# A change to a kernel

A Trainium2 kernel in raw Bass. Each change is traced through the code before it is run; then its result is given, and at the end why.

## The inputs

From the reference program:

~~~python
kernel_name = 'mk_seq_postln_d1_jaxref_r4_5dc73c'
_drawn_inputs = setup_inputs
def setup_inputs(seed: int=0):
    np.random.seed(seed)
    _w = jnp.asarray
    def _L0_attn_setup():
        import jax, jax.numpy as jnp
        import numpy as np
        B, L, D = (8, 1024, 256)
        key = jax.random.key(seed)
        k1, k2, k3, k4, k5 = jax.random.split(key, 5)
        s = 1.0 / np.sqrt(D)
        return {'x': jax.random.normal(k1, (B, L, D), dtype=jnp.float32), 'Wg': jax.random.uniform(k2, (1, D), dtype=jnp.float32, minval=-s, maxval=s), 'bg': jax.random.uniform(k3, (1,), dtype=jnp.float32, minval=-s, maxval=s), 'Wout': jax.random.uniform(k4, (D, D), dtype=jnp.float32, minval=-s, maxval=s), 'bout': jax.random.uniform(k5, (D,), dtype=jnp.float32, minval=-s, maxval=s)}
    _L0_attn_in = _L0_attn_setup()
    def _L0_ffn_setup():
        import jax, jax.numpy as jnp
        import numpy as np
        DIM = 256
        def _reference_tuple_inner(x, W_r, W_k, W_v, mu_r, mu_k):
            B, T, C = x.shape
            x_prev = jnp.concatenate([jnp.zeros((B, 1, C), x.dtype), x[:, :-1, :]], axis=1)
            xr = mu_r * x + (1.0 - mu_r) * x_prev
            xk = mu_k * x + (1.0 - mu_k) * x_prev
            r = jax.nn.sigmoid(jnp.einsum('btc,dc->btd', xr, W_r))
            k = jnp.einsum('btc,dc->btd', xk, W_k)
            k_act = jnp.square(jax.nn.relu(k))
            out = r * jnp.einsum('btc,dc->btd', k_act, W_v)
            new_state = x[:, -1, :]
            return (out, new_state)
        key = jax.random.key(seed)
        ks = jax.random.split(key, 6)
        B, T, C = (8, 512, DIM)
        x = jax.random.normal(ks[0], (B, T, C), dtype=jnp.float32)
        s = 1.0 / np.sqrt(C)
        W_r = jax.random.uniform(ks[1], (C, C), jnp.float32, -s, s)
        W_k = jax.random.uniform(ks[2], (C, C), jnp.float32, -s, s)
        W_v = jax.random.uniform(ks[3], (C, C), jnp.float32, -s, s)
        mu_r = jax.random.uniform(ks[4], (C,), jnp.float32)
        mu_k = jax.random.uniform(ks[5], (C,), jnp.float32)
        return {'x': x, 'W_r': W_r, 'W_k': W_k, 'W_v': W_v, 'mu_r': mu_r, 'mu_k': mu_k}
    _L0_ffn_in = _L0_ffn_setup()
    _d = {'L0_attn_x': _L0_attn_in['x'], 'L0_attn_Wg': _L0_attn_in['Wg'], 'L0_attn_bg': _L0_attn_in['bg'], 'L0_attn_Wout': _L0_attn_in['Wout'], 'L0_attn_bout': _L0_attn_in['bout'], 'L0_ffn_W_r': _L0_ffn_in['W_r'], 'L0_ffn_W_k': _L0_ffn_in['W_k'], 'L0_ffn_W_v': _L0_ffn_in['W_v'], 'L0_ffn_mu_r': _L0_ffn_in['mu_r'], 'L0_ffn_mu_k': _L0_ffn_in['mu_k']}
    _x0 = _d['L0_attn_x']
    _d['L0_attn_x'] = jax.random.normal(jax.random.fold_in(jax.random.key(seed), 1), (2, 2048, 256), dtype=_x0.dtype)
    del _x0
    return _d
def setup_inputs(seed=0):
    import zlib
    import numpy as np
    out = dict(_drawn_inputs(seed))
    spreads = {}
    factors = {'L0_ffn_W_r': 3.084, 'L0_ffn_mu_r': 6.452}
    for name, (base, spread) in spreads.items():
        noise = np.random.default_rng([zlib.crc32(name.encode()), seed]).standard_normal(out[name].shape)
        drawn = base * np.exp(spread * noise) if base else spread * noise
        out[name] = jnp.asarray(drawn.astype(out[name].dtype))
    for name, factor in factors.items():
        out[name] = (out[name] * factor).astype(out[name].dtype)
    return out
~~~

## The kernel

This version passes the check below. Lines that stand in the diff are not repeated here, as marked.

~~~python
from contextlib import ExitStack
import concourse.bass as bass
from concourse import mybir
P = 128
GROUP = 512
TILES = GROUP // P
ALU = mybir.AluOpType
ACT = mybir.ActivationFunctionType
F32 = mybir.dt.float32
# ... lines 10 to 16 stand in the diff
    def after(self, n=1):
        return Step(self.j + (self.b + n) // 2, (self.b + n) % 2)
    def count(self, each=1, part=None):
        return (self.j * 2 + self.b) * each + (each if part is None else part)
def build(nc, x, Wg, bg, WoutT, bout, WrT, WkT, WvT, mus, out):
    B, T, C = x.shape
    HALVES = C // P
    STEPS = B * T // GROUP
    assert B == 2 and C == 2 * P and T % GROUP == 0 and STEPS >= 6
    x_steps = x.rearrange("b (j k p) c -> b j p k c", p=P, k=TILES)
    out_steps = out.rearrange("b (j k p) c -> b j p k c", p=P, k=TILES)
    def rows(w):
        return w.rearrange("(h p) n -> p h n", p=P)
    with ExitStack() as ctx:
        def sb(name, shape, dtype=F32):
            return ctx.enter_context(nc.sbuf_tensor(name, shape, dtype))
        def psum(name, shape):
            return ctx.enter_context(nc.psum_tensor(name, shape, F32))
        def sem(name):
            return ctx.enter_context(nc.semaphore(name))
        wout = sb("wout", [P, HALVES, C])
        wk = sb("wk", [P, HALVES, C])
        wr = sb("wr", [P, HALVES, C])
        wv = sb("wv", [P, HALVES, C])
# ... lines 41 to 46 stand in the diff
        bout_parts = sb("bout_parts", [P, C], F32R)
        bout_hi = sb("bout_hi", [P, C], F32R)
        ones = sb("ones", [P, P], F32R)
        bg_col = sb("bg_col", [P, 1])
        mu = sb("mu", [P, 2, HALVES])
        one_minus_mu = sb("one_minus_mu", [P, 2, HALVES])
        ident = sb("ident", [P, P])
        minus_half = sb("minus_half", [P, TILES])
        minus_one = sb("minus_one", [P, TILES])
        eps = sb("eps", [P, TILES])
        settled_pool = sb("settled_pool", [P, 1])
        settled_dve = sb("settled_dve", [P, 1])
        x_tok = [sb(f"x_tok{b}", [P, TILES, C]) for b in range(2)]
        gated_x = [sb(f"gated_x{b}", [P, TILES, C]) for b in range(2)]
        gate = [sb(f"gate{b}", [P, 3, TILES]) for b in range(2)]
        decay = [sb(f"decay{b}", [P, GROUP]) for b in range(2)]
# ... lines 63 to 76 stand in the diff
        k_act = sb("k_act", [P, HALVES, GROUP])
        k_hi = sb("k_hi", [P, HALVES, GROUP], F32R)
        k_lo = sb("k_lo", [P, HALVES, GROUP], F32R)
        r_gate = sb("r_gate", [P, TILES, C])
        rv = sb("rv", [P, TILES, C])
        pair_yT_r = [psum(f"pair_yT_r{h}", [P, GROUP]) for h in range(2)]
        pair_gx_attn = [psum(f"pair_gx_attn{h}", [P, GROUP]) for h in range(2)]
# ... lines 84 to 90 stand in the diff
        s_mu = sem("s_mu")
        s_wk = sem("s_wk")
        s_wr = sem("s_wr")
        s_wv = sem("s_wv")
        s_ident = sem("s_ident")
        s_const = sem("s_const")
        s_zeros = sem("s_zeros")
        s_omm = sem("s_omm")
        s_bias_zero = sem("s_bias_zero")
        s_bias_hi = sem("s_bias_hi")
# ... lines 101 to 106 stand in the diff
        s_gate = sem("s_gate")
        s_one_minus = sem("s_one_minus")
        s_gx = sem("s_gx")
        s_decay_t = sem("s_decay_t")
        s_gx_t = sem("s_gx_t")
        s_decay = sem("s_decay")
        s_scan = sem("s_scan")
        s_hidden_hi = sem("s_hidden_hi")
        s_hidden_lo = sem("s_hidden_lo")
        s_attn = sem("s_attn")
        s_z1 = sem("s_z1")
        s_st1 = sem("s_st1")
        s_mom1 = sem("s_mom1")
        s_ln1 = sem("s_ln1")
        s_y = sem("s_y")
        s_yT = sem("s_yT")
        s_carry = sem("s_carry")
# ... lines 124 to 129 stand in the diff
        s_k_hi = sem("s_k_hi")
        s_k_lo = sem("s_k_lo")
        s_r = sem("s_r")
        s_sig = sem("s_sig")
        s_v = sem("s_v")
        s_rv = sem("s_rv")
        s_z2 = sem("s_z2")
        s_st2 = sem("s_st2")
# ... lines 138 to 143 stand in the diff
        def all_steps(engine, body):
            body(Step(0, 0), STEPS - 1)
            with engine.Fori(0, STEPS // 2 - 2) as i:
                body(Step(i, 1), 3)
# ... lines 148 to 153 stand in the diff
            return t[:, 2 * h:2 * h + 2, :].rearrange("p k c -> p (k c)")
        block = ctx.enter_context(nc.Block())
        @block.sync
        def _(sp):
            def load(step):
                if not starts(step, 2):
                    sp.wait_ge(s_dot, step.after(-2).count())
                    sp.wait_ge(s_gx, step.after(-2).count())
                    sp.wait_ge(s_z1, step.after(-2).count(2))
                sp.dma_start(x_tok[step.b][:, :, :], x_steps[step.b, step.j]).then_inc(s_x[step.b], 16)
            def store(step):
                sp.wait_ge(s_out, step.count())
                sp.dma_start(out_steps[step.b, step.j], out_tok[step.b][:, :, :]).then_inc(s_stored[step.b], 16)
            def body(step, to_come):
                if to_come >= 3:
                    load(step.after(3))
                if not starts(step, 1):
# ... lines 171 to 186 stand in the diff
            gp.memset(ident[:, :], 0.0).then_inc(s_const, 1)
            pool.wait_ge(s_const, 1)
            gp.affine_select(out=ident[:, :], in_=ident[:, :], compare_op=ALU.not_equal, fill=1.0, base=0,
                             pattern=[[-1, P]], channel_multiplier=1).then_inc(s_ident, 1)
# ... lines 191 to 196 stand in the diff
                    gp.tensor_tensor(hidden_lo[step.b][:, h, :], hidden[step.b][:, h, :], hidden_hi[step.b][:, h, :].bitcast(F32),
                                     ALU.subtract).then_inc(s_hidden_lo, 1)
            def scale_and_offset(n, s_small, s_moments, step):
                pool.wait_ge(s_moments, step.count())
                gp.tensor_tensor(norm[:, n, 0, :], moments[:, n, :, 1], eps[:, :], ALU.add).then_inc(s_small, 1)
                gp.tensor_tensor(norm[:, n, 1, :], moments[:, n, :, 0], minus_one[:, :], ALU.mult).then_inc(s_small, 1)
                pool.wait_ge(s_small, step.count(4, 2))
                gp.tensor_tensor(norm[:, n, 2, :], norm[:, n, 0, :], minus_half[:, :], ALU.pow).then_inc(s_small, 1)
# ... lines 205 to 225 stand in the diff
                    split_hidden(step.after(2))
# ... lines 227 to 255 stand in the diff
                if not starts(step, 2):
                    act.wait_ge(s_decay_t, step.after(-2).count())
                    act.wait_ge(s_gx_t, step.after(-2).count(2))
                sc.activation(gate[b][:, 1, :], gate[b][:, 0, :], ACT.Sigmoid, bias=bg_col[:, 0:1]).then_inc(s_gate, 1)
                act.wait_ge(s_gate, step.count())
                sc.activation(gate[b][:, 2, :], gate[b][:, 1, :], ACT.Identity, scale=-1.0, bias=1.0).then_inc(s_one_minus, 1)
                for k in range(TILES):
                    last = sc.activation(gated_x[b][:, k, :], x_tok[b][:, k, :], ACT.Copy, scale=gate[b][:, 1, k:k + 1])
                last.then_inc(s_gx, 1)
            def copy_decay(step):
                b = step.b
                act.wait_ge(s_decay_t, step.count())
# ... lines 268 to 274 stand in the diff
                    act.wait_ge(s_mix_r, step.after(-2).count(2))
                sc.activation(w[:, :, :, 0:1], w[:, :, :, GROUP:GROUP + 1], ACT.Copy).then_inc(s_carry, 1)
                act.wait_ge(s_carry, step.count())
# ... lines 278 to 286 stand in the diff
                    sc.activation(hidden_hi[step.b][:, h, :], hidden[step.b][:, h, :], ACT.Copy).then_inc(s_hidden_hi, 1)
            def norm1(step):
                act.wait_ge(s_ln1, step.count(4))
                for k in range(TILES):
                    sc.activation(y_tok[step.b][:, k, :], z1[:, k, :], ACT.Identity, scale=norm[:, 0, 2, k:k + 1],
                                  bias=norm[:, 0, 3, k:k + 1]).then_inc(s_y, 1)
            def relu_squared(step, h):
                act.wait_ge(s_k, step.count(2, h + 1))
                sc.activation(relu_k[:, h, :], pair_k_v[h][:, :], ACT.Relu).then_inc(s_relu, 1)
                act.wait_ge(s_relu, step.count(2, h + 1))
                sc.activation(k_act[:, h, :], relu_k[:, h, :], ACT.Square).then_inc(s_kact, 1)
                act.wait_ge(s_kact, step.count(2, h + 1))
                sc.activation(k_hi[:, h, :], k_act[:, h, :], ACT.Copy).then_inc(s_k_hi, 1)
            def r_sigmoid(step):
                for h in range(2):
# ... lines 302 to 308 stand in the diff
                if to_come >= 2:
                    copy_decay(step.after(2))
# ... lines 311 to 334 stand in the diff
            def gate_dot(step):
                b = step.b
                if not starts(step, 1):
                    dve.wait_ge(s_x[b], (step.j + b) * 16)
# ... lines 339 to 346 stand in the diff
                last.then_inc(s_dot, 1)
            def scan(step):
                b = step.b
                dve.wait_ge(s_decay, step.count())
                if not starts(step, 2):
                    dve.wait_ge(s_scan, step.after(-2).count(2))
                    dve.wait_ge(s_hidden_hi, step.after(-2).count(2))
                    dve.wait_ge(s_hidden_lo, step.after(-2).count(2))
                for h in range(HALVES):
                    dve.wait_ge(s_gx_t, step.count(2, h + 1))
                    v.tensor_tensor_scan(hidden[b][:, h, :], decay[b][:, :], pair_gx_attn[h][:, :],
                                         hidden[b][:, h, GROUP - 1:GROUP], ALU.mult, ALU.add).then_inc(s_scan, 1)
            def tile_stats(n, z, s_ready, s_st, s_mom, step):
                for k in range(TILES):
                    if k % 2 == 0:
                        dve.wait_ge(s_ready, step.count(2, k // 2 + 1))
                    last = v.bn_stats(stats[:, n, k, :], z[:, k, :])
                last.then_inc(s_st, 1)
                dve.wait_ge(s_st, step.count())
                v.tensor_copy(settled_dve[:, :], stats[:, n, 0, 0:1])
                for k in range(TILES):
                    last = v.bn_aggr(moments[:, n, k, :], stats[:, n, k, :])
                last.then_inc(s_mom, 1)
            def residual1(step, banks=pair_gx_attn):
                for h in range(2):
                    dve.wait_ge(s_attn, step.count(2, h + 1))
                    v.tensor_tensor(pair(z1, h), banks[h][:, :], pair(x_tok[step.b], h), ALU.add).then_inc(s_z1, 1)
# ... lines 374 to 384 stand in the diff
                for h in range(2):
# ... lines 386 to 396 stand in the diff
                if to_come >= 2:
# ... lines 398 to 404 stand in the diff
            for b in range(2):
                v.memset(hidden[b][:, :, GROUP - 1:GROUP], 0.0).then_inc(s_zeros, 1)
                v.memset(shifted[b][:, :, :, GROUP:GROUP + 1], 0.0).then_inc(s_zeros, 1)
            dve.wait_ge(s_gate_w, 32)
            gate_dot(Step(0, 0))
            gate_dot(Step(0, 1))
            dve.wait_ge(s_mu, 16)
            v.tensor_scalar(one_minus_mu[:, :, :], mu[:, :, :], -1.0, 1.0, ALU.mult, ALU.add).then_inc(s_omm, 1)
            dve.wait_ge(s_bout, 16 * 2)
            dve.wait_ge(s_bias_zero, 2)
            v.tensor_copy(bout_parts[0:1, :], bout_row[0:1, :]).then_inc(s_bias, 1)
            v.tensor_copy(bout_hi[LO_ROW:LO_ROW + 1, :], bout_row[LO_ROW:LO_ROW + 1, :]).then_inc(s_bias_hi, 1)
            dve.wait_ge(s_bias_hi, 1)
# ... lines 418 to 429 stand in the diff
            def transpose_gated(step):
                b = step.b
                pe.wait_ge(s_one_minus, step.count())
                if not starts(step, 2):
                    pe.wait_ge(s_decay, step.after(-2).count())
                for k in range(TILES):
                    last = t.transpose(decay_ps[b][:, k * P:(k + 1) * P],
                                       gate[b][:, 2, k:k + 1].to_broadcast([P, P]), ident[:, :])
                last.then_inc(s_decay_t, 1)
                pe.wait_ge(s_gx, step.count())
                if not starts(step, 2):
                    pe.wait_ge(s_z1, step.after(-1).count(2))
                if not starts(step, 1) and starts(step, 2):
                    pe.wait_ge(s_scan, 2)
                for h in range(HALVES):
                    for k in range(TILES):
                        last = t.transpose(pair_gx_attn[h][:, k * P:(k + 1) * P],
                                           gated_x[b][:, k, h * P:(h + 1) * P], ident[:, :])
                    last.then_inc(s_gx_t, 1)
            def token_product(banks, lhs, w, s_done):
                for h in range(2):
                    for k in (2 * h, 2 * h + 1):
                        for c in range(HALVES):
                            last = t.matmul(banks[h][:, (k % 2) * C:(k % 2 + 1) * C], lhs[:, c, k * P:(k + 1) * P],
                                            w[:, c, :], start=(c == 0), stop=(c == HALVES - 1))
                    last.then_inc(s_done, 1)
            def split_token_product(banks, x_hi, x_lo, w_hi, w_lo, s_done, bias=False):
                for h in range(2):
                    for k in (2 * h, 2 * h + 1):
                        columns = banks[h][:, (k % 2) * C:(k % 2 + 1) * C]
                        if bias:
                            t.matmul(columns, ones[:, :], bout_parts[:, :], start=True, stop=False)
                        for n, (x_part, w_part, c) in enumerate(
                                [(x, w, c) for c in range(HALVES) for x, w in ((x_lo, w_hi), (x_hi, w_lo), (x_hi, w_hi))]):
                            last = t.matmul(columns, x_part[:, c, k * P:(k + 1) * P], w_part[:, c, :],
                                            start=(n == 0 and not bias), stop=(n == 3 * HALVES - 1))
                    last.then_inc(s_done, 1)
            def attn(step, banks=pair_gx_attn):
# ... lines 468 to 520 stand in the diff
    import numpy as np
    import concourse.bacc as bacc
    from concourse.bass_utils import run_bass_kernel_spmd
    nc = bacc.Bacc("TRN2", target_bir_lowering=False, num_devices=1)
    arrays = {
        "x": L0_attn_x, "Wg": L0_attn_Wg, "bg": L0_attn_bg, "WoutT": np.transpose(L0_attn_Wout), "bout": L0_attn_bout,
        "WrT": np.transpose(L0_ffn_W_r), "WkT": np.transpose(L0_ffn_W_k), "WvT": np.transpose(L0_ffn_W_v),
        "mus": np.transpose(np.stack([L0_ffn_mu_k, L0_ffn_mu_r]).reshape(2, -1, P), (2, 0, 1)),
    }
    arrays = {n: np.ascontiguousarray(a) for n, a in arrays.items()}
    ins = [nc.dram_tensor(n, a.shape, mybir.dt.from_np(a.dtype), kind="ExternalInput").ap() for n, a in arrays.items()]
    out = nc.dram_tensor("out", arrays["x"].shape, F32, kind="ExternalOutput").ap()
    build(nc, *ins, out)
    ran = run_bass_kernel_spmd(nc, [arrays], core_ids=[0])
    return ran.results[0]["out"]
~~~

## The check

Each version is built for the chip and then run in the instruction-level simulator with its race detector on. The run must end, and the outputs must be finite and agree with the reference within bounds. A version can fail by a data race, a semaphore race, a deadlock, NaN or inf, wrong values, a read of memory that it has not written, or a refusal by the build. The simulator fills memory that was never written with NaN and refuses most reads of bytes that still belong to an earlier tile.

## Change 1, to the kernel above

~~~diff
--- before.py
+++ after.py
@@ -10,7 +10,7 @@
 F32R = mybir.dt.float32r
 EPS = 1e-5
 LO_ROW = 32
-WARM_UP = 16
+WARM_UP = (12, 4, 14)
 class Step:
     def __init__(self, j, b):
         self.j, self.b = j, b
@@ -41,6 +41,8 @@
         wg_rows = sb("wg_rows", [P, C])
         wout_hi = sb("wout_hi", [P, HALVES, C], F32R)
         wout_lo = sb("wout_lo", [P, HALVES, C], F32R)
+        wk_hi = sb("wk_hi", [P, HALVES, C], F32R)
+        wk_lo = sb("wk_lo", [P, HALVES, C], F32R)
         wv_hi = sb("wv_hi", [P, HALVES, C], F32R)
         wv_lo = sb("wv_lo", [P, HALVES, C], F32R)
         bout_row = sb("bout_row", [P, C])
@@ -63,14 +65,16 @@
         hidden = [sb(f"hidden{b}", [P, HALVES, GROUP]) for b in range(2)]
         y_tok = [sb(f"y_tok{b}", [P, TILES, C]) for b in range(2)]
         shifted = [sb(f"shifted{b}", [P, 2, HALVES, GROUP + 1]) for b in range(2)]
+        z2 = [sb(f"z2_{b}", [P, TILES, C]) for b in range(2)]
         out_tok = [sb(f"out_tok{b}", [P, TILES, C]) for b in range(2)]
         dot_terms = sb("dot_terms", [P, 2, TILES, C])
         z1 = sb("z1", [P, TILES, C])
-        z2 = sb("z2", [P, TILES, C])
         stats = sb("stats", [P, 2, TILES, 6])
         moments = sb("moments", [P, 2, TILES, 2])
         norm = sb("norm", [P, 2, 4, TILES])
         mixed = sb("mixed", [P, 2, HALVES, GROUP])
+        mixed_hi = sb("mixed_hi", [P, HALVES, GROUP], F32R)
+        mixed_lo = sb("mixed_lo", [P, HALVES, GROUP], F32R)
         hidden_hi = [sb(f"hidden_hi{b}", [P, HALVES, GROUP], F32R) for b in range(2)]
         hidden_lo = [sb(f"hidden_lo{b}", [P, HALVES, GROUP], F32R) for b in range(2)]
         relu_k = sb("relu_k", [P, HALVES, GROUP])
@@ -84,7 +88,7 @@
         pair_k_v = [psum(f"pair_k_v{h}", [P, GROUP]) for h in range(2)]
         decay_ps = [psum(f"decay_ps{b}", [P, GROUP]) for b in range(2)]
         s_x = [sem(f"s_x{b}") for b in range(2)]
-        s_x_first = [sem(f"s_x_first{k}") for k in range(TILES)]
+        s_x_first = [sem(f"s_x_first{h}") for h in range(2)]
         s_gate_w = sem("s_gate_w")
         s_bout = sem("s_bout")
         s_wout = sem("s_wout")
@@ -101,6 +105,8 @@
         s_bias = sem("s_bias")
         s_wout_hi = sem("s_wout_hi")
         s_wout_lo = sem("s_wout_lo")
+        s_wk_hi = sem("s_wk_hi")
+        s_wk_lo = sem("s_wk_lo")
         s_wv_hi = sem("s_wv_hi")
         s_wv_lo = sem("s_wv_lo")
         s_dot = sem("s_dot")
@@ -124,6 +130,8 @@
         s_shift = sem("s_shift")
         s_mix_k = sem("s_mix_k")
         s_mix_r = sem("s_mix_r")
+        s_mixed_hi = sem("s_mixed_hi")
+        s_mixed_lo = sem("s_mixed_lo")
         s_k = sem("s_k")
         s_relu = sem("s_relu")
         s_kact = sem("s_kact")
@@ -138,6 +146,9 @@
         s_mom2 = sem("s_mom2")
         s_ln2 = sem("s_ln2")
         s_out = sem("s_out")
+        s_last_act = sem("s_last_act")
+        s_last_dve = sem("s_last_dve")
+        s_last_stored = [sem(f"s_last_stored{h}") for h in range(2)]
         s_stored = [sem(f"s_stored{b}") for b in range(2)]
         def starts(step, before):
             return isinstance(step.j, int) and 2 * step.j + step.b < before
@@ -148,6 +159,9 @@
                 body(Step(i, 1).after(1), 3)
             for n in range(STEPS - 3, STEPS):
                 body(Step(n // 2, n % 2), STEPS - 1 - n)
+        LAST = Step(STEPS // 2 - 1, 1)
+        def y_banks(to_come):
+            return pair_yT_r if to_come else pair_gx_attn
         def flat(t):
             return t[:, :, :].rearrange("p k c -> p (k c)")
         def pair(t, h):
@@ -171,16 +185,21 @@
                     store(step.after(-1))
             for b in range(2):
                 sp.sem_inc(s_stored[b], 16)
-            for k in range(TILES):
-                sp.dma_start(x_tok[0][:, k, :], x_steps[0, 0][:, k, :]).then_inc(s_x_first[k], 16)
+            for h in range(2):
+                sp.dma_start(x_tok[0][:, 2 * h:2 * h + 2, :], x_steps[0, 0][:, 2 * h:2 * h + 2, :]).then_inc(s_x_first[h], 16)
+            sp.dma_start(wout[:, :, :], rows(WoutT)).then_inc(s_wout, 16)
             load(Step(0, 1))
             sp.dma_start(wk[:, :, :], rows(WkT)).then_inc(s_wk, 16)
             sp.dma_start(wv[:, :, :], rows(WvT)).then_inc(s_wv, 16)
+            sp.dma_start(wr[:, :, :], rows(WrT)).then_inc(s_wr, 16)
             load(Step(1, 0))
             all_steps(sp, body)
-            store(Step(STEPS // 2 - 1, 1))
-            for b in range(2):
-                sp.wait_ge(s_stored[b], 16 * (STEPS // 2 + 1))
+            sp.wait_ge(s_last_dve, 1)
+            sp.dma_start(out_steps[LAST.b, LAST.j][:, 2:4, :], out_tok[LAST.b][:, 2:4, :]).then_inc(s_last_stored[1], 16)
+            sp.wait_ge(s_stored[0], 16 * (STEPS // 2 + 1))
+            sp.wait_ge(s_stored[1], 16 * (STEPS // 2))
+            for h in range(2):
+                sp.wait_ge(s_last_stored[h], 16)
         @block.gpsimd
         def _(pool):
             gp = nc.gpsimd
@@ -191,6 +210,11 @@
             for tile, value in ((minus_half, -0.5), (minus_one, -1.0), (eps, EPS)):
                 gp.memset(tile[:, :], value).then_inc(s_const, 1)
             pool.wait_ge(s_const, 4)
+            def split_mixed(step):
+                for h in range(HALVES):
+                    pool.wait_ge(s_mixed_hi, step.count(2, h + 1))
+                    gp.tensor_tensor(mixed_lo[:, h, :], mixed[:, 0, h, :], mixed_hi[:, h, :].bitcast(F32),
+                                     ALU.subtract).then_inc(s_mixed_lo, 1)
             def split_hidden(step):
                 for h in range(HALVES):
                     pool.wait_ge(s_hidden_hi, step.count(2, h + 1))
@@ -205,21 +229,22 @@
                 pool.wait_ge(s_small, step.count(4, 3))
                 gp.tensor_tensor(norm[:, n, 3, :], norm[:, n, 1, :], norm[:, n, 2, :], ALU.mult).then_inc(s_small, 1)
             def residual2(step):
-                if not starts(step, 1):
-                    pool.wait_ge(s_out, step.after(-1).count())
                 for h in range(2):
                     pool.wait_ge(s_rv, step.count(2, h + 1))
-                    gp.tensor_tensor(pair(z2, h), pair(rv, h), pair(y_tok[step.b], h), ALU.add).then_inc(s_z2, 1)
+                    gp.tensor_tensor(pair(z2[step.b], h), pair(rv, h), pair(y_tok[step.b], h), ALU.add).then_inc(s_z2, 1)
             def norm2(step):
                 if not starts(step, 2):
                     pool.wait_ge(s_stored[step.b], step.j * 16 + 16)
                 pool.wait_ge(s_ln2, step.count(4, 4))
                 gp.tensor_tensor(settled_pool[:, :], norm[:, 1, 3, 0:1], norm[:, 1, 2, 0:1], ALU.mult)
                 for k in range(TILES):
-                    last = gp.tensor_scalar(out_tok[step.b][:, k, :], z2[:, k, :], norm[:, 1, 2, k:k + 1],
+                    last = gp.tensor_scalar(out_tok[step.b][:, k, :], z2[step.b][:, k, :], norm[:, 1, 2, k:k + 1],
                                             norm[:, 1, 3, k:k + 1], ALU.mult, ALU.add)
                 last.then_inc(s_out, 1)
             def body(step, to_come):
+                split_mixed(step)
+                if not starts(step, 1):
+                    residual2(step.after(-1))
                 if to_come >= 1:
                     scale_and_offset(0, s_ln1, s_mom1, step.after(1))
                 if to_come >= 2:
@@ -227,29 +252,19 @@
                 if not starts(step, 1):
                     scale_and_offset(1, s_ln2, s_mom2, step.after(-1))
                     norm2(step.after(-1))
-                residual2(step)
-            pool.wait_ge(s_wout_hi, 1)
-            gp.tensor_tensor(flat(wout_lo), flat(wout), flat(wout_hi).bitcast(F32), ALU.subtract).then_inc(s_wout_lo, 1)
-            split_hidden(Step(0, 0))
             scale_and_offset(0, s_ln1, s_mom1, Step(0, 0))
             split_hidden(Step(0, 1))
-            pool.wait_ge(s_wv_hi, 1)
-            gp.tensor_tensor(flat(wv_lo), flat(wv), flat(wv_hi).bitcast(F32), ALU.subtract).then_inc(s_wv_lo, 1)
             all_steps(pool, body)
-            last_step = Step(STEPS // 2 - 1, 1)
-            scale_and_offset(1, s_ln2, s_mom2, last_step)
-            norm2(last_step)
+            scale_and_offset(1, s_ln2, s_mom2, LAST)
         @block.scalar
         def _(act):
             sc = nc.scalar
+            sc.preload_act_table(ACT.Sigmoid)
             act.dma_start(wg_rows[:, :], Wg.to_broadcast([P, C])).then_inc(s_gate_w, 16)
             act.dma_start(bg_col[:, :], bg.rearrange("(a n) -> a n", a=1).to_broadcast([P, 1])).then_inc(s_gate_w, 16)
-            act.dma_start(wout[:, :, :], rows(WoutT)).then_inc(s_wout, 16)
             for row in (0, LO_ROW):
                 act.dma_start(bout_row[row:row + 1, :], bout.rearrange("(a n) -> a n", a=1)).then_inc(s_bout, 16)
             act.dma_start(mu[:, :, :], mus).then_inc(s_mu, 16)
-            act.dma_start(wr[:, :, :], rows(WrT)).then_inc(s_wr, 16)
-            sc.preload_act_table(ACT.Sigmoid)
             def gate_and_gated_x(step):
                 b = step.b
                 act.wait_ge(s_dot, step.count())
@@ -268,7 +283,7 @@
                 if not starts(step, 2):
                     act.wait_ge(s_scan, step.after(-2).count(2))
                 sc.activation(decay[b][:, :], decay_ps[b][:, :], ACT.Copy).then_inc(s_decay, 1)
-            def shift(step):
+            def shift(step, banks):
                 b = step.b
                 w = shifted[b]
                 if not starts(step, 2):
@@ -278,9 +293,16 @@
                 for h in range(HALVES):
                     act.wait_ge(s_yT, step.count(2, h + 1))
                     for n in range(2):
-                        last = sc.activation(w[:, n, h, 1:GROUP + 1], pair_yT_r[h][:, :], ACT.Copy,
+                        last = sc.activation(w[:, n, h, 1:GROUP + 1], banks[h][:, :], ACT.Copy,
                                              scale=one_minus_mu[:, n, h:h + 1])
                     last.then_inc(s_shift, 1)
+            def mixed_high(step):
+                for h in range(HALVES):
+                    act.wait_ge(s_mix_k, step.count(2, h + 1))
+                    sc.activation(mixed_hi[:, h, :], mixed[:, 0, h, :], ACT.Copy).then_inc(s_mixed_hi, 1)
+            def weight_high(w, w_hi, s_loaded, s_high):
+                act.wait_ge(s_loaded, 16)
+                sc.activation(flat(w_hi), flat(w), ACT.Copy).then_inc(s_high, 1)
             def hidden_high(step):
                 for h in range(HALVES):
                     act.wait_ge(s_scan, step.count(2, h + 1))
@@ -302,7 +324,8 @@
                     act.wait_ge(s_r, step.count(2, h + 1))
                     sc.activation(pair(r_gate, h), pair_yT_r[h][:, :], ACT.Sigmoid).then_inc(s_sig, 1)
             def body(step, to_come):
-                shift(step)
+                shift(step, y_banks(to_come))
+                mixed_high(step)
                 if to_come >= 2:
                     gate_and_gated_x(step.after(2))
                 relu_squared(step, 0)
@@ -311,24 +334,30 @@
                 relu_squared(step, 1)
                 if to_come >= 2:
                     hidden_high(step.after(2))
-                r_sigmoid(step)
                 if to_come >= 1:
                     norm1(step.after(1))
+                r_sigmoid(step)
             act.wait_ge(s_gate_w, 32)
             gate_and_gated_x(Step(0, 0))
             copy_decay(Step(0, 0))
-            act.wait_ge(s_wout, 16)
-            sc.activation(flat(wout_hi), flat(wout), ACT.Copy).then_inc(s_wout_hi, 1)
+            weight_high(wout, wout_hi, s_wout, s_wout_hi)
+            hidden_high(Step(0, 0))
             gate_and_gated_x(Step(0, 1))
             copy_decay(Step(0, 1))
-            hidden_high(Step(0, 0))
+            weight_high(wk, wk_hi, s_wk, s_wk_hi)
             hidden_high(Step(0, 1))
-            act.wait_ge(s_wv, 16)
-            sc.activation(flat(wv_hi), flat(wv), ACT.Copy).then_inc(s_wv_hi, 1)
+            weight_high(wv, wv_hi, s_wv, s_wv_hi)
             norm1(Step(0, 0))
             act.wait_ge(s_omm, 1)
             act.wait_ge(s_zeros, 4)
             all_steps(act, body)
+            act.wait_ge(s_ln2, LAST.count(4))
+            for k in (0, 1):
+                last = sc.activation(out_tok[LAST.b][:, k, :], z2[LAST.b][:, k, :], ACT.Identity,
+                                     scale=norm[:, 1, 2, k:k + 1], bias=norm[:, 1, 3, k:k + 1])
+            last.then_inc(s_last_act, 1)
+            act.wait_ge(s_last_act, 1)
+            act.dma_start(out_steps[LAST.b, LAST.j][:, 0:2, :], out_tok[LAST.b][:, 0:2, :]).then_inc(s_last_stored[0], 16)
         @block.vector
         def _(dve):
             v = nc.vector
@@ -339,8 +368,8 @@
                 if not starts(step, 2):
                     dve.wait_ge(s_gate, step.after(-2).count())
                 for k in range(TILES):
-                    if starts(step, 1):
-                        dve.wait_ge(s_x_first[k], 16)
+                    if starts(step, 1) and k % 2 == 0:
+                        dve.wait_ge(s_x_first[k // 2], 16)
                     last = v.tensor_tensor_reduce(out=dot_terms[:, b, k, :], in0=x_tok[b][:, k, :], in1=wg_rows[:, :],
                                                   scale=1.0, scalar=0.0, op0=ALU.mult, op1=ALU.add,
                                                   accum_out=gate[b][:, 0, k:k + 1])
@@ -374,11 +403,11 @@
             def split_k(step, h):
                 dve.wait_ge(s_k_hi, step.count(2, h + 1))
                 v.tensor_tensor(k_lo[:, h, :], k_act[:, h, :], k_hi[:, h, :].bitcast(F32), ALU.subtract).then_inc(s_k_lo, 1)
-            def mix(step):
+            def mix(step, banks):
                 for n, s_mix in ((0, s_mix_k), (1, s_mix_r)):
                     for h in range(HALVES):
                         dve.wait_ge(s_shift, step.count(2, h + 1))
-                        v.scalar_tensor_tensor(out=mixed[:, n, h, :], in0=pair_yT_r[h][:, :], scalar=mu[:, n, h:h + 1],
+                        v.scalar_tensor_tensor(out=mixed[:, n, h, :], in0=banks[h][:, :], scalar=mu[:, n, h:h + 1],
                                                in1=shifted[step.b][:, n, h, 0:GROUP], op0=ALU.mult,
                                                op1=ALU.add).then_inc(s_mix, 1)
             def gate_v(step):
@@ -386,11 +415,14 @@
                     dve.wait_ge(s_v, step.count(2, h + 1))
                     dve.wait_ge(s_sig, step.count(2, h + 1))
                     v.tensor_tensor(pair(rv, h), pair_k_v[h][:, :], pair(r_gate, h), ALU.mult).then_inc(s_rv, 1)
+            def weight_low(w, w_hi, w_lo, s_high, s_low):
+                dve.wait_ge(s_high, 1)
+                v.tensor_tensor(flat(w_lo), flat(w), flat(w_hi).bitcast(F32), ALU.subtract).then_inc(s_low, 1)
             def body(step, to_come):
                 if to_come >= 2:
                     gate_dot(step.after(2))
-                mix(step)
                 if to_come >= 1:
+                    mix(step, y_banks(to_come))
                     residual1(step.after(1))
                     tile_stats(0, z1, s_z1, s_st1, s_mom1, step.after(1))
                 split_k(step, 0)
@@ -398,7 +430,10 @@
                     scan(step.after(2))
                 split_k(step, 1)
                 if not starts(step, 1):
-                    tile_stats(1, z2, s_z2, s_st2, s_mom2, step.after(-1))
+                    before = step.after(-1)
+                    tile_stats(1, z2[before.b], s_z2, s_st2, s_mom2, before)
+                if to_come == 1:
+                    mix(step.after(1), y_banks(0))
                 gate_v(step)
             v.memset(bout_parts[:, :].bitcast(F32), 0.0).then_inc(s_bias_zero, 1)
             v.memset(ones[:, :].bitcast(F32), 1.0).then_inc(s_bias_zero, 1)
@@ -418,12 +453,28 @@
             v.tensor_tensor(bout_parts[LO_ROW:LO_ROW + 1, :], bout_row[LO_ROW:LO_ROW + 1, :],
                             bout_hi[LO_ROW:LO_ROW + 1, :].bitcast(F32), ALU.subtract).then_inc(s_bias, 1)
             dve.wait_ge(s_zeros, 4)
+            weight_low(wout, wout_hi, wout_lo, s_wout_hi, s_wout_lo)
             scan(Step(0, 0))
+            for h in range(HALVES):
+                dve.wait_ge(s_hidden_hi, h + 1)
+                v.tensor_tensor(hidden_lo[0][:, h, :], hidden[0][:, h, :], hidden_hi[0][:, h, :].bitcast(F32),
+                                ALU.subtract).then_inc(s_hidden_lo, 1)
             scan(Step(0, 1))
+            weight_low(wk, wk_hi, wk_lo, s_wk_hi, s_wk_lo)
             residual1(Step(0, 0), pair_k_v)
             tile_stats(0, z1, s_z1, s_st1, s_mom1, Step(0, 0))
+            weight_low(wv, wv_hi, wv_lo, s_wv_hi, s_wv_lo)
             all_steps(dve, body)
-            tile_stats(1, z2, s_z2, s_st2, s_mom2, Step(STEPS // 2 - 1, 1))
+            for h in range(2):
+                dve.wait_ge(s_rv, LAST.count(2, h + 1))
+                v.tensor_tensor(pair(z2[LAST.b], h), pair(rv, h), pair(y_tok[LAST.b], h), ALU.add).then_inc(s_z2, 1)
+            dve.wait_ge(s_ln2, LAST.after(-1).count(4, 2))
+            tile_stats(1, z2[LAST.b], s_z2, s_st2, s_mom2, LAST)
+            dve.wait_ge(s_ln2, LAST.count(4))
+            for k in (2, 3):
+                last = v.tensor_scalar(out_tok[LAST.b][:, k, :], z2[LAST.b][:, k, :], norm[:, 1, 2, k:k + 1],
+                                       norm[:, 1, 3, k:k + 1], ALU.mult, ALU.add)
+            last.then_inc(s_last_dve, 1)
         @block.tensor
         def _(pe):
             t = nc.tensor
@@ -468,53 +519,69 @@
                 pe.wait_ge(s_hidden_hi, step.count(2))
                 pe.wait_ge(s_hidden_lo, step.count(2))
                 split_token_product(banks, hidden_hi[step.b], hidden_lo[step.b], wout_hi, wout_lo, s_attn, bias=True)
-            def transpose_y(step):
+            def transpose_y(step, banks):
                 pe.wait_ge(s_y, step.count(4))
-                if not starts(step, 1):
+                if banks is pair_yT_r and not starts(step, 1):
                     pe.wait_ge(s_sig, step.after(-1).count(2))
                 for h in range(HALVES):
                     for k in range(TILES):
-                        last = t.transpose(pair_yT_r[h][:, k * P:(k + 1) * P],
+                        last = t.transpose(banks[h][:, k * P:(k + 1) * P],
                                            y_tok[step.b][:, k, h * P:(h + 1) * P], ident[:, :])
                     last.then_inc(s_yT, 1)
             def k_product(step):
-                pe.wait_ge(s_mix_k, step.count(2))
-                if not starts(step, 1):
+                if starts(step, 1):
+                    pe.wait_ge(s_wk_hi, 1)
+                    pe.wait_ge(s_wk_lo, 1)
+                else:
                     pe.wait_ge(s_rv, step.after(-1).count(2))
+                for c in range(HALVES):
+                    pe.wait_ge(s_mixed_hi, step.count(2, c + 1))
+                    for h in range(HALVES):
+                        for w_part in (wk_lo, wk_hi):
+                            t.matmul(pair_k_v[h][:, :], w_part[:, c, h * P:(h + 1) * P], mixed_hi[:, c, :],
+                                     start=(c == 0 and w_part is wk_lo), stop=False)
+                pe.wait_ge(s_mixed_lo, step.count(2))
                 for h in range(HALVES):
                     for c in range(HALVES):
-                        last = t.matmul(pair_k_v[h][:, :], wk[:, c, h * P:(h + 1) * P], mixed[:, 0, c, :],
-                                        start=(c == 0), stop=(c == HALVES - 1))
+                        last = t.matmul(pair_k_v[h][:, :], wk_hi[:, c, h * P:(h + 1) * P], mixed_lo[:, c, :],
+                                        start=False, stop=(c == HALVES - 1))
                     last.then_inc(s_k, 1)
             def r_product(step):
+                if starts(step, 1):
+                    pe.wait_ge(s_wr, 16)
                 pe.wait_ge(s_mix_r, step.count(2))
                 token_product(pair_yT_r, mixed[:, 1], wr, s_r)
             def v_product(step):
+                if starts(step, 1):
+                    pe.wait_ge(s_wv_hi, 1)
+                    pe.wait_ge(s_wv_lo, 1)
                 pe.wait_ge(s_k_hi, step.count(2))
                 pe.wait_ge(s_k_lo, step.count(2))
                 split_token_product(pair_k_v, k_hi, k_lo, wv_hi, wv_lo, s_v)
             def body(step, to_come):
-                transpose_y(step)
                 if to_come >= 1:
+                    transpose_y(step, pair_yT_r)
                     attn(step.after(1))
                 k_product(step)
                 if to_come >= 2:
                     transpose_gated(step.after(2))
                 r_product(step)
+                if to_come == 1:
+                    transpose_y(step.after(1), y_banks(0))
                 v_product(step)
+            def keep_warm(n):
+                for _ in range(n):
+                    t.matmul(pair_yT_r[0][:, 0:P], ident[:, :], ident[:, :], start=True, stop=True)
             pe.wait_ge(s_ident, 1)
-            for _ in range(WARM_UP):
-                t.matmul(pair_k_v[0][:, 0:P], ident[:, :], ident[:, :], start=True, stop=True)
+            keep_warm(WARM_UP[0])
             transpose_gated(Step(0, 0))
+            keep_warm(WARM_UP[1])
             pe.wait_ge(s_wout_hi, 1)
             pe.wait_ge(s_wout_lo, 1)
             pe.wait_ge(s_bias, 2)
+            attn(Step(0, 0), pair_k_v)
             transpose_gated(Step(0, 1))
-            attn(Step(0, 0), pair_k_v)
-            pe.wait_ge(s_wk, 16)
-            pe.wait_ge(s_wr, 16)
-            pe.wait_ge(s_wv_hi, 1)
-            pe.wait_ge(s_wv_lo, 1)
+            keep_warm(WARM_UP[2])
             all_steps(pe, body)
 def kernel(L0_attn_x, L0_attn_Wg, L0_attn_bg, L0_attn_Wout, L0_attn_bout, L0_ffn_W_r, L0_ffn_W_k, L0_ffn_W_v,
            L0_ffn_mu_r, L0_ffn_mu_k):
~~~

### Trace

1. The diff, in order.
 - `WARM_UP` becomes a tuple.
 - New SBUF: `wk_hi/lo`, a second `z2`, `mixed_hi/lo`. `s_x_first` becomes two semaphores. New semaphores for the wk split, the mixed split and the last stores.
 - SP: x loads in halves, `wout` and `wr` loads moved here, the last store split in two.
 - Pool: `split_mixed`; `residual2` moved one body later and its `s_out` wait dropped; weight splits and the last `norm2` removed.
 - ACT: bank argument in `shift`, `mixed_high`, reordered prologue, half of the last normalisation and its store.
 - DVE: `weight_low`, step 0's `hidden_lo`, `mix(7)` moved into body 6, step 7's z2 add and half of its normalisation.
 - PE: `k_product` in three products, `transpose_y(7)` into `pair_gx_attn`, reordered prologue.

2. Trip counts. B=2, T=2048, GROUP=512 give STEPS=8. Bodies run as n=0, then 1 to 4 in the loop, then 5, 6, 7 with `to_come` 2, 1, 0. LAST is Step(3,1), n=7.

3. Prologue order, a cycle? ACT: gate(0), decay(0), wout_hi, hidden_high(0), gate(1), decay(1), wk_hi, hidden_high(1), wv_hi, norm1(0). DVE: wout_lo, scan(0), hidden_lo(0), scan(1), wk_lo, residual1(0), stats, wv_lo. PE: gated(0), attn(0), gated(1). attn(0) needs hidden_lo(0), which needs hidden_high(0) and scan(0); both come before anything that needs gated(1). No cycle.

4. Do two engines on `s_hidden_lo` make its wait ambiguous? DVE adds 2 for step 0, Pool adds 2 for step 1. Pool reaches `split_hidden(Step(0, 1))` only after `scale_and_offset(0, ..., Step(0, 0))`, which waits `s_mom1`, behind attn(0), which itself waited `s_hidden_lo` at 2. Pool's increments cannot fill that count.

5. New `k_product`. Each `pair_k_v[h]` bank gets one `start` (c=0, `wk_lo`), three more hi products, then two with `mixed_lo`; the two halves are separate banks, so one start does not clear the other's bits. `mixed_hi` is written by ACT on `s_mix_k(n)`, which follows `s_yT(n)`, issued by PE after k_product(n-1). The matmuls complete in program order by the Trainium skill's page on TensorE. `mixed` for n+1 waits through `s_yT(n+1)` on k_product(n), which waited `s_mixed_lo`. Writers of all new operands precede the reads: step 0 waits `s_wk_hi` and `s_wk_lo`.

6. `transpose_y(7)` into `pair_gx_attn`. It waits `s_y` at 32, which follows `s_ln1(7)` and so residual1(7)'s read of attn(7). `mix(7)` sits before `gate_v(6)` on DVE and needs shift(7), after r_sigmoid(6) on ACT; r_product(6) precedes transpose_y(7) on PE, so it runs. r_product(7) overwrites `pair_yT_r`, read by r_sigmoid(6): k_product(7) first waits `s_rv(6)`, and `gate_v(6)` waits `s_sig(6)`. Ordered.

7. Moved `residual2`. Body n runs residual2(n-1) before scale_and_offset(0, n+1), and norm1(n+1) overwrites that `y_tok` only after `s_ln1(n+1)`. `gate_v(n)` overwrites `rv` after tile_stats(1, n-1) has waited `s_z2(n-1)`. Both hold.

8. Tail on DVE: moments and z2. `s_ln2` is awaited at `LAST.after(-1).count(4, 2)` = 26, after Pool's two reads of `moments` for step 6. `z2[1]` was last read by norm2(5); DVE has by then waited `s_z2` at 14, from residual2(6), which follows norm2(5) on Pool, and each Pool core finishes its share in order. `s_z2` at 15 and 16 comes from DVE, after 14 was seen. These close.

9. Tail: `out_tok[1]`. Is its previous content stored before step 7 writes it? In `norm2`, the guard is `pool.wait_ge(s_stored[step.b], step.j * 16 + 16)`. `s_stored[1]` starts at 16 by `sp.sem_inc`, and stores 1, 3, 5 bring it to 32, 48, 64. For step 7 the guard would be 3·16+16 = 64, store(5) finished reading. But `norm2(last_step)` is removed. Its last remaining call, norm2(6), waits on `s_stored[0]`.

10. The replacements: ACT does `act.wait_ge(s_ln2, LAST.count(4))` (32) and writes `out_tok[LAST.b][:, k, :]` for k=0,1; DVE waits the same 32 and writes k=2,3. `s_ln2` comes from Pool arithmetic and does not depend on `s_stored[1]`.

11. Could another chain carry it? store(5) is issued in SP body 6 after `s_out(5)`. Its completion reaches only `s_stored[1]` at 64. That value is awaited by `sp.wait_ge(s_stored[1], 16 * (STEPS // 2))`, on SP at the very end, after `s_last_dve`, so later than DVE's writes, and SP signals nothing after it that ACT waits for before its writes. Pool's wait for step 5 is 48, store(3). The ACT and DVE bodies contain no `s_stored` wait. Issuing order on SP gives nothing: the Trainium skill's page on DMA says the completion semaphore is the ordering that an author has. So the DMA read of `out_tok[1]` by store(5) and the ACT and DVE writes for step 7 are unordered.

12. Remaining places. The two last stores cover 0:2 and 2:4, each behind its own producer and semaphore. New SBUF is 16 KiB per partition; the buffers listed come to about 165 KiB, well below 208. `keep_warm` writes `pair_yT_r[0]` on PE ahead of transpose_y(0).

13. Forecast: no deadlock or build refusal is seen. The missing order on `out_tok[1]` holds on every schedule, even though timing would usually let store(5) finish and the values come out right. A detector that goes by ordering should report a data race between store(5) and step 7's normalisation.

Verdict before the run: it fails with a data race (chance of passing: 9 in 100).

### Result

The version failed with a data race.

~~~text
RaceCondition: Single-core race (core 0)
WRITE(out_tok1) without proper synchronization with prior op READ(out_tok1) that updates s_stored1 to 64, but this WRITE only waited on s_stored1 >= 48. The prior op is SDMA packets on HWDGE queue of SP (qSPDynamicHW) engines 0,1,2,3,4,5,6,7,8,9,10,11,12,13,14,15 (#18 on engine 0).
Prior Instruction I-131 :  SP DMACopy wait:S[s_out]>=6 out=[dt.float32@out_set+786432:[[256, 128], [32768, 4], [1, 256]]] in=[dt.float32@out_tok1_set:[[1024, 128], [256, 4], [1, 256]]] queue=qSPDynamicHW mode=Copy oob_is_err=True cce_op=AluOpType.bypass single_packet=False ant_dge_precooked=True  update:S[s_stored1]+=16
Current Instruction I-1261 : DVE TensorScalarPtr wait:S[s_ln2]>=32 out=[dt.float32@out_tok1_set+512:[[1024, 128], [1, 256]]] in=[dt.float32@z2_1_set+512:[[1024, 128], [1, 256]], dt.float32@norm_set+26:[[32, 128], [1, 1]], dt.float32@norm_set+30:[[32, 128], [1, 1]]] op0=AluOpType.mult reverse0=False op1=AluOpType.add reverse1=False apply_transpose=False is_tensor_scalar_addr=False is_scalar_tensor_tensor=False is_tensor_tensor_scan=False negate_second_output=False 
~~~

## Trying a fix

Steps 9 to 11 found this: I-131 is store(5), which lifts s_stored1 to 64; I-1261 is DVE's k=2 write, covered only to 48. The repair needs a wait for 64 before the last writes on both DVE and ACT, whose k=0,1 half has the same gap.

~~~diff
--- before.py
+++ after.py
@@ -353,4 +353,5 @@
             all_steps(act, body)
             act.wait_ge(s_ln2, LAST.count(4))
+            act.wait_ge(s_stored[LAST.b], LAST.j * 16 + 16)
             for k in (0, 1):
                 last = sc.activation(out_tok[LAST.b][:, k, :], z2[LAST.b][:, k, :], ACT.Identity,
@@ -472,4 +473,5 @@
             tile_stats(1, z2[LAST.b], s_z2, s_st2, s_mom2, LAST)
             dve.wait_ge(s_ln2, LAST.count(4))
+            dve.wait_ge(s_stored[LAST.b], LAST.j * 16 + 16)
             for k in (2, 3):
                 last = v.tensor_scalar(out_tok[LAST.b][:, k, :], z2[LAST.b][:, k, :], norm[:, 1, 2, k:k + 1],
~~~

Both waits ask for 3·16+16 = 64, which the initial 16 and stores 1, 3 and 5 supply. No later DMA adds to s_stored[1], so the count is unambiguous. Store(5) depends on s_out(5), not on the tail, so no cycle arises. No memory is added. The remaining risk is a second race in the reordered tail or prologue that the first report hid, though the counts there appear to close. Chance of passing: 88 in 100.

The patched version passed the check.

The pass confirms the two waits together; neither was run alone, and the patched version was not run on a chip. They cure the fault: store(5) must complete before ACT and DVE overwrite its source. What is given up is any overlap of the last normalisation with that store. One wait for 64 on Pool before `scale_and_offset(1, s_ln2, s_mom2, LAST)` would be another place, since both writers wait for `s_ln2`; it was not run.

## Why change 1 failed

The rule that decides is in the Trainium skill's DMA page: a DMA's completion semaphore is the order that an author has. No later DMA in the rings of store(5) is awaited before the last writes of `out_tok[1]`, so they need the full count of store(5), awaited directly or carried by another wait. Before the change, the guard inside `norm2(last_step)` protected these lines. A chip has no order here either, so a late store(5) could send out step 7's rows; not run.

The trace in hindsight. The forecast was right, and by the true cause. Steps 9 to 11 decided it. Step 10's claim that `s_ln2` does not depend on `s_stored[1]` is too wide: Pool passes norm2(5)'s wait for 48 before `s_ln2` reaches 32, so it carries 48, though not the 64 that is needed. One figure is off: step 12's "about 165 KiB" recounts to about 161 KiB for the listed buffers, still far below 208. The 16 KiB of growth is right: 4 for `wk_hi/lo`, 4 for `z2`, 8 for `mixed_hi/lo`. The other counts (32, 26, 14, 64) hold. The patched version keeps the reordered prologue and the moved `mix(7)`, so the simulator bears out that steps 3 to 8 closed rightly there. No second fault showed.

To carry over. When a change moves a write of a buffer that a store reads to other engines, list every wait in the removed call and find where each buffer-free wait, here `s_stored`, is made again, or carried by another wait, before the new writes.
